# A change to a kernel

A Trainium2 kernel in raw Bass. Each change is traced through the code before it is run; then its result is given, and at the end why.

## The inputs

From the reference program:

~~~python
kernel_name = 'mk_gnn_resnorm_d2_gnn_r8_18dec5'
~~~

The reference program's inputs, by name, type and shape:

~~~text
x: float32 [12500, 16]
src: int32 [400000]
dst: int32 [400000]
edge_attr_16: float32 [400000, 16]
edge_type_8: int32 [400000]
L0_gnn_W_e: float32 [16, 256]
L0_gnn_b_e: float32 [256]
L0_gnn_bias: float32 [16]
L1_gnn_edge_emb: float32 [8, 256]
L1_gnn_w_ih: float32 [48, 16]
L1_gnn_w_hh: float32 [48, 16]
L1_gnn_b_ih: float32 [48]
L1_gnn_b_hh: float32 [48]
~~~

## The kernel

This version passes the check below. Parts that the changes do not touch are left out, as marked.

~~~python
import concourse.bass as bass
from concourse import mybir
P = 128
F = 16
K2 = F * F
ALU = mybir.AluOpType
ACT = mybir.ActivationFunctionType
AX = mybir.AxisListType
F32 = mybir.dt.float32
F32R = mybir.dt.float32r
I32 = mybir.dt.int32
U16 = mybir.dt.uint16
BF16 = mybir.dt.bfloat16
G = 25
START = [0, 8, 15, G]
NS = len(START) - 1
LN_AT = (0, 12, 34, 56, 78, 98)
N_LN = len(LN_AT) - 1
PICKED = [4, 5, 6, 7, 13, 14, 21, 22, 23, 24, 20]
H = ((10, 10), (11, 10))
HM = max(max(h) for h in H)
SCUT = [[[sum(p < START[j] for p in PICKED[:h]) for j in range(NS + 1)] for h in hs] for hs in H]
HCUT = [[(0, 5, h) for h in hs] for hs in H]
NH = 2
TURN = (10, 12)
RING = 4
FILL = (8, 8)
WARM = 10
FIRST_S = (8, 8)
S_AT, T_AT, R_AT = (4, 1), (5, 3), (6, 5)
GATHERED = [[[[g for g in range(START[j], START[j + 1]) if g not in PICKED[:h]] for j in range(NS)] for h in hs] for hs in H]
assert all(2 * n % RING == 0 and n >= max(hs) for n, hs in zip(TURN, H))
HALF_1 = 5
MADE_0 = (H[0][0], HALF_1)
FIRST_GATHERED = [[[g for g in range(START[j], START[j + 1]) if g not in PICKED[m:h[0]]] for j in range(NS)] for m, h in zip(MADE_0, H)]
FIRST_PAIRS = [(5, 6), (6, 8), (8, 10)] + ([(10, 11)] if H[1][0] == 11 else [])
assert all(c[1] == HALF_1 for c in HCUT[1])
SUMMED = [(0, 4), (4, 6), (6, 10), (10, 11)]
assert all(PICKED[t] == PICKED[a] + t - a for a, b in SUMMED for t in range(a, b))
PAIRS = [[[(t, min(t + 2, h)) for t in range(0, h, 2)] for h in hs] for hs in H]
AFTER_OWN = ([{3: 0, 5: 1, 6: 2, 7: 3, 8: 4, 12: 5, 13: 6}] * 2, [{5: 0, 6: 1, 9: 2, 10: 3, 11: 4, 12: 5}] * 2)
AFTER_SUMS = (10, 7)
AFTER_LAST = ([{1: 8, 2: 9}] * 2, [{1: 6, 2: 7, 3: 8, 4: 9}, {1: 7, 2: 8, 3: 9, 4: 10}])
SUB = 4
GPAD = -(-G // SUB) * SUB
WN = 32
TC, NG = 5, 20
CHUNKS = (0, 1, 4, 2, 3)
PER_ROW = 98
ROW_MUL, ROW_SHIFT = 2675, 17
NG_MUL, NG_SHIFT = 205, 12
NG_LAST = PER_ROW - (TC - 1) * NG
assert 0 < NG_LAST <= NG and NG_LAST % 2 == 0 and CHUNKS[0] != TC - 1 != CHUNKS[-1] and all(n * NG_MUL >> NG_SHIFT == n // NG for n in range(PER_ROW))
BLK = P * G
LOG_WN = 5
ROW = 8
N_WIN = SUB
SUB_OF = [g % SUB for g in range(G)]
SUB_COLS = [SUB_OF.count(s) for s in range(SUB)]
COLUMN = [sum(SUB_COLS[:SUB_OF[g]]) + SUB_OF[:g].count(SUB_OF[g]) for g in range(G)]
FIRST_POS = [min(g for g in range(G) if SUB_OF[g] == s) for s in range(SUB)]
LAST_POS = [max(g for g in range(G) if SUB_OF[g] == s) for s in range(SUB)]
def build(nc, x, src, src_pick, dst, dst_rows_in, ea, etype, W_e, b_e, bias, A_t, w_ihT, w_hhT, b_ih, b_hh, out):
    N, NB = x.shape[0], src.shape[0]
    T = A_t.shape[0] // F
    assert NB % 2 == 1 and NB <= P and T * F == P
    R = P
    C = PER_ROW
    assert C == LN_AT[-1] and C * R >= N
    assert all((b - a - 1) * (F + 1) + P <= 512 for a, b in zip(LN_AT, LN_AT[1:]))
    ZW = K2 + 1 + F
    ZS = ZW + 1
    NPAD = N + P
    assert NPAD >= C * R
    N_MAX = (N - 1) // WN + 1
    AGG1 = 32
    ROWS1 = AGG1 + F
    FULL, LEFT = divmod(N, PER_ROW)
    assert FULL == P - 1 and 0 < LEFT < PER_ROW and (N // 2) * ROW_MUL < 2 ** 24
    assert all((n // 2) * ROW_MUL >> ROW_SHIFT == n // PER_ROW for n in range(N))
    GB = 7
    GC, GW = 4 * F, P
    n_gate = C // (2 * GB)
    N_HT = -(-C // 4)
    HT_OF = [int(g % 5 in (1, 3)) for g in range(N_HT)]
    OUT = ((0, 3), (3, 5), (5, 7))
    EARLY = OUT[1][1]
    assert OUT[-1][1] == n_gate
    assert (GB - 1) * GC + GW <= 512 and n_gate * 2 * GB == C
    PB = 512
    ROW_SHARE = (0, 5, 10, 2 * GB)
    ROWS_AHEAD = 3
    assert ROWS_AHEAD * 2 * GB * P <= G * ZS and 2 * GB * P <= BLK and R == P
    h_dram = nc.dram_tensor("h_rows", [C * R, F], F32, kind="Internal").ap()
    span_dram = nc.dram_tensor("block_span", [NB, ROW], I32, kind="Internal").ap()
    mod_dram = nc.dram_tensor("src_mod_rows", [NB, HM * P], U16, kind="Internal").ap()
    grp_dram = nc.dram_tensor("src_grp", [NB, P * HM], I32, kind="Internal").ap()
    from contextlib import ExitStack
    with ExitStack() as ctx:
        def sb(name, shape, dt=F32):
            return ctx.enter_context(nc.sbuf_tensor(name, shape, dt))[tuple(slice(None) for _ in shape)]
        def ps(name, shape):
            return ctx.enter_context(nc.psum_tensor(name, shape, F32))[tuple(slice(None) for _ in shape)]
        def sem(name):
            return ctx.enter_context(nc.semaphore(name))
# ... lines 106 to 110 left out
        HALF = [max(c[j + 1] - c[j] for cs in HCUT for c in cs) for j in range(NH)]
        pick = [sb(f"pick{j}", [P, TC, HALF[j] * P], F32R) for j in range(NH)]
        dist = [sb(f"dist{j}", [P, max(HALF) * P], BF16) for j in range(2)]
        chunk_node_i = sb("chunk_node_i", [P, TC], I32)
        chunk_node = sb("chunk_node", [P, TC])
        table_p = [sb(f"table_{n}", [P, PER_ROW * F], F32R) for n in ("hi", "lo")]
        neg_node = sb("neg_node", [P, TC])
        one = sb("one", [P, 1])
        zero = sb("zero", [P, 1])
        grp = [sb(f"grp{b}", [P, HM], I32) for b in range(2)]
        grp_hot = sb("grp_hot", [P, HM, NG])
        cand = sb("cand", [P, RING, F, NG])
        xs = [z[0][b][:, :, K2 + 1:ZW] for b in range(2)], [
            m[:, G * ZS - 2 - G * F:G * ZS - 2].rearrange("p (g f) -> p g f", f=F) for m in z_mem]
        idx = [sb(f"idx{b}", [P, G], I32) for b in range(2)]
        dstb = [sb(f"dstb{b}", [P, GPAD], I32) for b in range(2)]
        eab = [sb(f"eab{b}", [P, G, F]) for b in range(2)]
        typ = [sb(f"typ{b}", [P, G], I32) for b in range(2)]
        table = sb("table", [P, PER_ROW * F])
        dst_mem = sb("dst_mem", [P, BLK])
        dst_rows = dst_mem[0:NB, :].bitcast(I32)
# ... lines 132 to 136 left out
        span = sb("span", [NB, ROW], I32)
        span_hi = sb("span_hi", [NB, SUB], I32)
        span_row = sb("span_row", [1, NB, ROW], I32)
        lo_i = dst_mem[:, 0:ROW * NB].bitcast(I32).rearrange("p (b c) -> p b c", c=ROW)
        lo_f = sb("lo_f", [P, NB, SUB])
        col_i = sb("col_i", [P, P], I32)
        col_f = sb("col_f", [P, P])
        ident = sb("ident", [P, P])
        sumS = sb("sumS", [P, 3 * P])
# ... lines 146 to 148 left out
        gate_w = sb("gate_w", [P, GW])
        bias_b = sb("bias_b", [R, F])
        ya, yb = (z_mem[1][0:R, k * C * F:(k + 1) * C * F].rearrange("r (c f) -> r c f", f=F) for k in range(2))
        rz = z_mem[1][0:R, 2 * C * F:4 * C * F].rearrange("r (c f) -> r c f", f=2 * F)
        h_pad = z_mem[1][0:R, 2 * C * F:4 * C * F].rearrange("r (c f) -> r c f", f=2 * F)
        st = [sb(f"st{k}", [R, C]) for k in range(4)]
        eps = sb("eps", [R, 1])
        w_sum = sb("w_sum", [P, 3])
        psM = ps("psM", [P, PB])
        psTR = ps("psTR", [P, PB])
        psT, psR = psTR[:, 0:3 * P], psTR[:, 3 * P:4 * P]
        psN = ps("psN", [P, RING, PB])
        psD = [ps(f"psD{b}", [P, PB]) for b in range(2)]
        coef = [[m[:, 0:G * F].rearrange("p (g n) -> p g n", n=F) for m in psD],
                [psD[0][:, b * G * T:(b + 1) * G * T].rearrange("p (g n) -> p g n", n=T) for b in range(2)]]
        rel = [psD[1 - b][:, PB - GPAD:PB] for b in range(2)]
        assert G * F <= PB - GPAD
        s_w = sem("s_w")
        s_zero = sem("s_zero")
        s_nz = sem("s_nz")
        s_n = sem("s_n")
        s_w0z = sem("s_w0z")
        s_const = sem("s_const")
        s_sr = sem("s_sr")
        s_mod = sem("s_mod")
        s_modd = sem("s_modd")
# ... lines 175 to 216 left out
        L = []
# ... lines 218 to 234 left out
        def gates(g):
            j = g % 2 * 2
            return psN[0:R, j:j + 2, 0:GB * GC].rearrange("r j (c k) -> r j c k", k=GC)
        def ln_cols(g):
            return slice(LN_AT[g], LN_AT[g + 1])
        gate_rows = [z_mem[0][:, n * 2 * GB * P:(n + 1) * 2 * GB * P] for n in range(ROWS_AHEAD)] + [dst_mem[:, 0:2 * GB * P]]
        def rows_of_gate(g, n):
            c0, c1 = ROW_SHARE[n], ROW_SHARE[n + 1]
            to = gate_rows[g % len(gate_rows)][:, c0 * P:c1 * P].rearrange("p (c r) -> p c r", r=P)
            return to, nodeT[:, 0:C * P].rearrange("p (r c) -> p c r", c=C)[:, g * 2 * GB + c0:g * 2 * GB + c1, :]
        def gate_cols(g0, g1):
            return slice(g0 * 2 * GB, g1 * 2 * GB)
        def cols(t, c):
            return t[:, c:c + C * (R - 1) + 1:C]
        def rows_at(t, c0, c1):
            return t[0:2 * F, 0:C * R].rearrange("p (r c) -> p c r", c=C)[:, c0:c1, :]
        def chunk(t, c):
            g = NG if c < TC - 1 else NG_LAST
            return t[:, c * NG * F:(c * NG + g) * F].rearrange("p (f g) -> p f g", g=g)
        def table_parts(t, order):
            whole = (TC - 1) * NG * F
            return (t[:, 0:whole].rearrange(f"p (c {order}) -> p c f g", c=TC - 1, f=F),
                    t[:, whole:PER_ROW * F].rearrange(f"p ({order}) -> p f g", f=F))
        def load_table(eng, rows):
            p16 = FULL // 16 * 16
            for a, b in ((0, p16), (p16, FULL)):
                eng.dma_start(table[a:b, :],
                              rows[a * PER_ROW:b * PER_ROW, :].rearrange("(p s) f -> p (s f)", s=PER_ROW)).then_inc(s_tab, 16)
            eng.dma_start(table[FULL:P, 0:LEFT * F],
                          rows[FULL * PER_ROW:N, :].rearrange("(p s) f -> p (s f)", s=LEFT)).then_inc(s_tab, 16)
        def got_of(k, buf, j, r):
            return 16 * (len(GATHERED[k][buf][j]) * (r + 1) + (len(FIRST_GATHERED[k][j]) - len(GATHERED[k][0][j]) if buf == 0 else 0))
        def ahead(k, buf, r):
            return sum(H[k]) * r + buf * H[k][0]
        def picked_of(k, buf, r, n):
            return ahead(k, buf, r) + H[k][1] + n
        def cand_of(k, buf, r, n):
            return ahead(k, buf, r) + RING + n
        def for_each_block(eng, first_body, body):
            n = (NB - 3) // 2
            first_body()
            body(1, 1, 0)
            with eng.Fori(1, n) as i:
                for b in range(2):
                    body(2 * i + b, b, i)
            for b in range(2 * n, NB):
                body(b, b % 2, b // 2)
        def windows_of(eng, b):
            _, (n_win,) = nc.values_load_multi_w_load_instructions(
                span_row[0:1, bass.ds(b, 1), N_WIN:N_WIN + 1].rearrange("p a b -> p (a b)"), [eng.engine], min_val=0,
                max_val=N_MAX, skip_runtime_bounds_check_because="a count, worked out from the destinations")
            return n_win
        def counter(eng, name):
            at = eng.alloc_register(name)
            eng.reg_mov(at, 0)
            return at
        def for_each_window(eng, n_win, extra, body):
            with eng.Fori(1, n_win) as q:
                x = eng.snap(extra, min_val=0, max_val=NB * N_MAX)
                body(x, q)
                eng.reg_mov(extra, x + 1)
        block = ctx.enter_context(nc.Block())
        @block.sync
        def _(sp):
            def store_nodes(rows, tile, cs, s):
                p16 = FULL // 16 * 16
                for a, b in ((0, p16), (p16, FULL)):
                    sp.dma_start(rows[a * C:b * C, :].rearrange("(r c) f -> r c f", c=C)[:, cs, :], tile[a:b, cs, :]).then_inc(s, 16)
                if cs.start < LEFT:
                    c1 = min(cs.stop, LEFT)
                    sp.dma_start(rows[FULL * C + cs.start:FULL * C + c1, :].rearrange("(r c) f -> r c f", r=1),
                                 tile[FULL:P, cs.start:c1, :]).then_inc(s, 16)
            def load_idx(k, b, buf):
                sp.dma_start(idx[buf][:], src[bass.ds(b, 1), :].rearrange("a (p g) -> (a p) g", p=P)).then_inc(L[k]["idx"][buf], 16)
            def load(k, b, buf):
                s = L[k]["inp"][buf]
                sp.dma_start(dstb[buf][:], dst[bass.ds(b, 1), :].rearrange("a (p g) -> (a p) g", p=P)).then_inc(s, 16)
                if k == 0:
                    sp.dma_start(eab[buf][:].rearrange("p g f -> p (g f)"),
                                 ea[bass.ds(b, 1), :].rearrange("a (p n) -> (a p) n", p=P)).then_inc(s, 16)
                else:
                    sp.dma_start(typ[buf][:], etype[bass.ds(b, 1), :].rearrange("a (p g) -> (a p) g", p=P)).then_inc(s, 16)
            def load_half(k, b, buf, j):
                at = slice(HCUT[k][buf][j] * P, HCUT[k][buf][j + 1] * P)
                sp.dma_start(src_mod[buf][:, at], mod_dram[bass.ds(b, 1), at].rearrange("a n -> (a n)")
                             .partition_broadcast(P)).then_inc(L[k]["src"][buf][j], 16)
            def load_grp(k, b, buf):
                sp.dma_start(grp[buf][:], grp_dram[bass.ds(b, 1), :]
                             .rearrange("a (p t) -> (a p) t", p=P)).then_inc(L[k]["grp"][buf], 16)
            def load_first():
                at = slice(HALF_1 * P, H[1][0] * P)
                sp.dma_start(src_mod[0][:, at], mod_dram[0:1, at].rearrange("a n -> (a n)").partition_broadcast(P)).then_inc(s_first, 16)
                sp.dma_start(grp[0][:], grp_dram[0:1, :].rearrange("a (p t) -> (a p) t", p=P)).then_inc(s_first, 16)
            def load_src(k, b, buf):
                for j in range(NH):
                    load_half(k, b, buf, j)
                load_grp(k, b, buf)
            def edge_loads(k):
                l = L[k]
                def more(b, buf, r):
                    def half(j):
                        sp.wait_ge(l["pick_act"], TC * (NH * b + j + 1) + 1)
                        sp.sem_inc(s_loads)
                        load_half(k, b + 2, buf, j)
# ... lines 339 to 341 left out
                    load_grp(k, b + 2, buf)
                    sp.wait_ge(l["rel"], b + 1)
                    sp.wait_ge(l["coef"], b + 1)
                    sp.sem_inc(s_loads)
                    load(k, b + 2, buf)
# ... lines 347 to 411 left out
        N_TAB = 48
        N_W = 11 * 16
# ... lines 414 to 417 left out
                def body(b, buf, r, first=False):
                    pool.wait_ge(l["idx"][buf], 16 * (r + 1))
                    pool.wait_ge(l["free"], b + 1)
                    pool.sem_inc(s_turn)
                    n = 0
                    for j in range(NS):
                        for g in (FIRST_GATHERED[k] if first else GATHERED[k][buf])[j]:
                            if not first:
                                if n in AFTER_OWN[k][buf]:
                                    pool.wait_ge(l["picked"], picked_of(k, buf, r, AFTER_OWN[k][buf][n] + 1))
                                    pool.sem_inc(s_turn)
                                if n in AFTER_LAST[k][buf]:
                                    pool.wait_ge(l["picked"], picked_of(k, 1 - buf, r - 1 + buf, AFTER_LAST[k][buf][n] + 1))
                                    pool.sem_inc(s_turn)
                                if n == AFTER_SUMS[k]:
                                    pool.wait_ge(l["mm"], b)
                                    pool.sem_inc(s_turn)
                            n += 1
                            pool.indirect_dma_start(
                                xs[k][buf][:, g, :], None, table,
                                bass.IndirectOffsetOnAxis(ap=idx[buf][:, g:g + 1], axis=0),
                            ).then_inc(l["got"][buf][j], 16)
# ... lines 440 to 461 left out
            def copy_rows(g):
                if g >= len(gate_rows):
                    pool.wait_ge(s_g, g - len(gate_rows) + 1)
                pool.tensor_copy(*rows_of_gate(g, 2)).then_inc(s_row[2], 1)
# ... lines 466 to 477 left out
        def _(act):
            def evacuate(k):
                l = L[k]
                extra = counter(act, f"act_extra{k}")
                def sums_to_rows(tp, tS, w):
                    act.wait_ge(tp, w + 1)
                    if k == 0:
                        act.copy(sumT[:].rearrange("p a b -> p (a b)"), psT).then_inc(tS, 1)
                    else:
                        act.copy(sumT[:, 0, :], psT[:, 0:P]).then_inc(tS, 1)
                def pick_half(b, buf, r, j):
                    n, lo, hi = TC * (NH * b + j), HCUT[k][buf][j] * P, HCUT[k][buf][j + 1] * P
                    def distances(*turns):
                        for i in turns:
                            if i == 0 and isinstance(b, int) and b == 0:
                                act.wait_ge(s_first, 32)
                            elif i == 0:
                                act.wait_ge(l["src"][buf][j], 16 * (r + buf))
                            c = CHUNKS[i]
                            act.wait_ge(l["pick_act"], n + i)
                            act.activation(dist[(TC * j + i) % 2][:, 0:hi - lo], src_mod[buf][:, lo:hi],
                                           ACT.Abs, bias=neg_node[:, c:c + 1]).then_inc(l["dist"], 1)
                    def picks(*turns):
                        for i in turns:
                            if i == 0:
                                act.wait_ge(l["picked"], picked_of(k, 1 - buf, r - 1 + buf, HCUT[k][1 - buf][j + 1]))
                            act.wait_ge(l["dist"], n + i + 1)
                            act.activation(pick[j][:, CHUNKS[i], 0:hi - lo], dist[(TC * j + i) % 2][:, 0:hi - lo], ACT.Relu,
                                           bias=one[:, 0:1], scale=-1.0).then_inc(l["pick_act"], 1)
                    return distances, picks
                def whole_half(b, buf, r, j):
                    distances, picks = pick_half(b, buf, r, j)
                    for turns in ((0, 1), (2, 3), (4,)):
                        distances(*turns)
                        picks(*turns)
                def copy_coef(b, buf, r):
                    act.wait_ge(l["inp"][buf], 32 * (r + 1))
                    act.wait_ge(l["z"], NS * b)
                    act.wait_ge(l["match"], b)
                    act.copy(coef[0][buf], eab[buf][:]).then_inc(l["coef"], 1)
                def sums_to_sbuf(mS):
                    W = ZW if k == 0 else P
                    act.copy(sumS[:, 0:W], psM[:, 0:W]).then_inc(mS, 1)
                def first_sums(b):
                    act.wait_ge(l["mm"], b + 1)
                    sums_to_sbuf(l["mS"])
                def first_rows(b):
                    sums_to_rows(l["tp"], l["tS"], b)
                def sums_of_windows(n_win):
                    def window(x, q):
                        act.wait_ge(l["mm_x"], x + 2)
                        sums_to_sbuf(l["mS_x"])
                        sums_to_rows(l["tp_x"], l["tS_x"], x)
                    with act.If(n_win > 1):
                        for_each_window(act, n_win, extra, window)
                def begin():
                    if k == 0:
                        copy_coef(0, 0, 0)
                        whole_half(1, 1, 0, 0)
                    else:
                        whole_half(0, 0, 0, 1)
                def first_body():
                    if k == 1:
                        whole_half(1, 1, 0, 0)
                    whole_half(1, 1, 0, 1)
                    if k == 0:
                        copy_coef(1, 1, 0)
                        act.wait_ge(s_meta, 1)
                    whole_half(2, 0, 1, 0)
                    n_win = windows_of(act, 0)
                    first_sums(0)
                    first_rows(0)
                    if k == 0:
                        copy_coef(2, 0, 1)
                    sums_of_windows(n_win)
                def body(b, buf, r):
                    more1 = not (isinstance(b, int) and b + 1 >= NB)
                    more2 = not (isinstance(b, int) and b + 2 >= NB)
                    n_win = windows_of(act, b)
                    if k == 0:
                        if more1:
                            whole_half(b + 1, 1 - buf, r + buf, 1)
                        if more2:
                            distances, picks = pick_half(b + 2, buf, r + 1, 0)
                            distances(0, 1)
                        first_sums(b)
                        if more2:
                            picks(0, 1)
                        first_rows(b)
                        if more2:
                            copy_coef(b + 2, buf, r + 1)
                    else:
                        if more1:
                            distances, picks = pick_half(b + 1, 1 - buf, r + buf, 1)
                            distances(0, 1)
                            picks(0, 1)
                        first_sums(b)
                        if more1:
                            distances(2, 3)
                            picks(2, 3)
                        first_rows(b)
                        if more1:
                            distances(4)
                            picks(4)
                        if more2:
                            distances, picks = pick_half(b + 2, buf, r + 1, 0)
                            distances(0, 1)
                            picks(0, 1)
                    if more2:
                        distances(2, 3)
                        picks(2, 3)
                        distances(4)
                        picks(4)
                    sums_of_windows(n_win)
                return begin, lambda: for_each_block(act, first_body, body)
            def h_to_rows():
                for g in range(N_HT):
                    if HT_OF[g] == 0:
                        c0, c1 = 4 * g, min(4 * g + 4, C)
                        act.wait_ge(s_ht, g + 1)
                        act.copy(rows_at(nodeT, c0, c1), psN[0:2 * F, (g + 1) % 4, 0:(c1 - c0) * R].rearrange("p (c r) -> p c r", r=R)).then_inc(s_hc[0], 1)
            act.wait_ge(s_init, 1)
            load_table(act, x)
            act.wait_ge(s_zero, 1)
            act.copy(nodeT[:], zero[:, 0:1].to_broadcast([P, NPAD])).then_inc(s_nz, 1)
            act.wait_ge(s_tab, N_TAB)
            for rows, hi in zip(table_parts(table, "g f"), table_parts(table_p[0], "f g")):
                ins = act.copy(hi, rows)
            ins.then_inc(s_hi, 1)
            act.wait_ge(s_node, 1)
            begin, blocks_of = evacuate(0)
# ... lines 609 to 612 left out
            def roots(summed, n, cs, done):
                act.wait_ge(summed, n)
                act.activation(st[2][:, cs], st[1][:, cs], ACT.Sqrt, bias=eps[:, 0:1], scale=1.0 / F).then_inc(done, 1)
# ... lines 616 to 626 left out
            def squares(g):
                act.wait_ge(s_var1, g + 1)
                act.activation(ya[:, gate_cols(g, g + 1), :], yb[:, gate_cols(g, g + 1), :], ACT.Square).then_inc(s_sq1, 1)
            def sigmoids(g):
                cs = gate_cols(g, g + 1)
                act.wait_ge(s_g, g + 1)
                act.activation(rz[:, cs, :].rearrange("r (j c) k -> r j c k", j=2), gates(g)[:, :, :, 0:2 * F],
                               ACT.Sigmoid).then_inc(s_sig, 1)
            def copy_rows(g):
                if g >= len(gate_rows):
                    act.wait_ge(s_g, g - len(gate_rows) + 1)
                act.copy(*rows_of_gate(g, 1)).then_inc(s_row[1], 1)
            act.wait_ge(s_agg[1], 1)
            for g in range(ROWS_AHEAD):
# ... lines 641 to 656 left out
        def _(pe):
            def sums(k):
                l = L[k]
                extra = counter(pe, f"pe_extra{k}")
                W = ZW if k == 0 else P
                def bank(buf, t):
                    return (TURN[k] * buf + t) % RING
                def pick_rows(b, buf, r, t):
                    j = max(j for j in range(NH) if HCUT[k][buf][j] <= t)
                    at = (t - HCUT[k][buf][j]) * P
                    if t >= RING:
                        pe.wait_ge(l["cand"], cand_of(k, buf, r, t - RING + 1))
                    else:
                        last = max(u for u in range(H[k][1 - buf]) if (u - t - TURN[k]) % RING == 0)
                        pe.wait_ge(l["cand"], cand_of(k, 1 - buf, r - 1 + buf, last + 1))
                    for i, c in enumerate(CHUNKS):
                        if at == 0:
                            pe.wait_ge(l["pick_act"], TC * (NH * b + j) + i + 2)
                        rows = psN[:, bank(buf, t), 0:NG * F].rearrange("p (f g) -> p f g", g=NG)
                        for part in range(2):
                            cells = chunk(table_p[part], c)
                            mm = pe.matmul(rows[:, :, 0:cells.shape[2]], pick[j][:, c, at:at + P], cells,
                                           start=(i == 0 and part == 0), stop=(i == TC - 1 and part == 1))
                    mm.then_inc(l["picked"], 1)
                def flush_transposes(tp):
                    if k == 0:
                        for c in range(2):
                            pe.transpose(psT[:, c * P:c * P + P], sumS[:, c * P:c * P + P], ident[:])
                        pe.transpose(psT[:, 2 * P:3 * P], sumS[:, 2 * P:3 * P], ident[:]).then_inc(tp, 1)
                    else:
                        pe.transpose(psT[:, 0:P], sumS[:, 0:P], ident[:]).then_inc(tp, 1)
                def flush_result(res):
                    if k == 0:
                        for c in range(2):
                            pe.matmul(psR[:, 0:P], W0[:, c, :], sumT[:, c, :], start=(c == 0), stop=False)
                        pe.matmul(psR[:, 0:P], W0[:, 2, :], sumT[:, 2, :], start=False, stop=True).then_inc(res, 1)
                    else:
                        pe.matmul(psR[:, 0:P], A1[:], sumT[:, 0, :], start=True, stop=True).then_inc(res, 1)
                def first_transposes(b):
                    pe.wait_ge(l["mS"], b + 1)
                    pe.wait_ge(l["acc"], SUB * b + 1)
                    flush_transposes(l["tp"])
                def first_result(b):
                    pe.wait_ge(l["tS"], b + 1)
                    flush_result(l["res"])
                def sum_block(buf, mm_done, steps_of=None):
                    for g in range(G):
                        s = SUB_OF[g]
                        if steps_of is not None and g in START:
                            pe.wait_ge(l["z"], NS * (steps_of + 1) + START.index(g) + 1)
                        mm = pe.matmul(psM[s * WN:(s + 1) * WN, 0:W], onehot[buf][:, g, :], z[k][buf][:, g, 0:W],
                                       start=(g == FIRST_POS[s]), stop=(g == LAST_POS[s]))
                    mm.then_inc(mm_done, 1)
                def keep_busy():
                    pe.wait_ge(l["cand"], cand_of(k, 0, (NB - 1) // 2, H[k][0]))
                    fill(FILL[k])
                def fill(n):
                    for i in range(n):
                        pe.matmul(psN[:, 0, 0:NG * F], table_p[0][:, i * P:(i + 1) * P], table_p[0][:, 0:NG * F], start=True, stop=True)
                def sums_of_windows(b, buf, n_win):
                    def window(x, q):
                        pe.wait_ge(l["match_x"], x + 1)
                        sum_block(buf, l["mm_x"])
                        pe.wait_ge(l["mS_x"], x + 1)
                        pe.wait_ge(l["acc"], SUB * b + SUB + 1)
                        pe.wait_ge(l["acc_x"], SUB * x + 1)
                        flush_transposes(l["tp_x"])
                        pe.wait_ge(l["tS_x"], x + 1)
                        flush_result(l["res_x"])
                        pe.wait_ge(l["acc_x"], SUB * x + SUB + 1)
                    with pe.If(n_win > 1):
                        for_each_window(pe, n_win, extra, window)
                    pe.sem_inc(l["free"], 1)
                def first_body():
# ... lines 731 to 737 left out
                    n_win = windows_of(pe, 0)
                    pe.wait_ge(l["match"], 1)
                    pe.wait_ge(l["z"], 2 * NS)
                    sum_block(0, l["mm"])
                    for t in range(FIRST_S[k], H[k][1]):
# ... lines 743 to 746 left out
                def body(b, buf, r):
                    more1 = not (isinstance(b, int) and b + 1 >= NB)
                    n_win = windows_of(pe, b)
                    if not more1:
                        keep_busy()
                    for t in range(H[k][1 - buf]):
                        if more1:
                            pick_rows(b + 1, 1 - buf, r + buf, t)
                        if t == S_AT[k]:
                            pe.wait_ge(l["match"], b + 1)
                            if more1:
                                pe.wait_ge(l["z"], NS * (b + 1) + NS)
                                sum_block(buf, l["mm"])
                            else:
                                sum_block(buf, l["mm"], b)
                        if t == T_AT[k]:
                            first_transposes(b)
                        if t == R_AT[k]:
                            first_result(b)
                            sums_of_windows(b, buf, n_win)
# ... lines 767 to 772 left out
            for g in range(N_LN):
                if g >= 4:
                    pe.wait_ge(s_nm, g - 3)
                for i in range(LN_AT[g + 1] - LN_AT[g]):
                    t = pe.transpose(psN[0:R, g % 4, i * (F + 1):i * (F + 1) + P], cols(nodeT, LN_AT[g] + i), ident[:])
                t.then_inc(s_nt, 1)
            for g in range(N_HT):
                pe.wait_ge(s_hs, 1 + max(n for n in range(N_LN) if LN_AT[n] <= min(4 * g + 4, C) - 1))
                if g >= 4:
                    pe.wait_ge(s_hc[HT_OF[g - 4]], HT_OF[:g - 3].count(HT_OF[g - 4]))
                else:
                    pe.wait_ge(s_nm, (N_LN if g == 3 else g + 2))
                for c in range(4 * g, min(4 * g + 4, C)):
                    t = pe.transpose(psN[0:2 * F, (g + 1) % 4, (c - 4 * g) * R:(c - 4 * g + 1) * R],
# ... lines 787 to 804 left out
        def _(dve):
            steps = [0]
            def step(ins):
                steps[0] += 1
                ins.then_inc(s_v, 1)
                dve.wait_ge(s_v, steps[0])
            def bc(t, n):
                return t.unsqueeze(2).to_broadcast([t.shape[0], t.shape[1], n])
            def split_table(k):
                whole = table if k == 0 else h[:].rearrange("r c f -> r (c f)")
                if k == 0:
                    dve.wait_ge(s_hi, 1)
                else:
                    for rows, hi in zip(table_parts(whole, "g f"), table_parts(table_p[0], "f g")):
                        step(dve.tensor_copy(hi, rows))
                for rows, hi, rest in zip(table_parts(whole, "g f"), table_parts(table_p[0], "f g"), table_parts(table_p[1], "f g")):
                    step(dve.tensor_tensor(rest, rows, hi, ALU.subtract))
                dve.sem_inc(s_split, 1)
            def aggregate(k):
# ... lines 824 to 827 left out
                extra = counter(dve, f"dve_extra{k}")
                def add_run(res, acc, w, s):
                    if s == 0:
                        dve.wait_ge(res, w + 1)
                    dve.wait_ge(acc, SUB * w + s + 1)
                    v = nodeT[p0:p1, bass.ds(dve.snap(at[s], min_val=0, max_val=N - 1), WN)]
                    return dve.tensor_tensor(v, v, psR[p0:p1, s * WN:(s + 1) * WN], ALU.add).then_inc(acc, 1)
                def group_hot(b, buf, r):
                    if isinstance(b, int) and b == 0:
                        dve.wait_ge(s_first, 32)
                    else:
                        dve.wait_ge(l["grp"][buf], 16 * (r + buf))
                    dve.tensor_tensor(grp_hot[:, 0:H[k][buf], :], col_f[:, 0:NG].unsqueeze(1).to_broadcast([P, H[k][buf], NG]),
                                      bc(grp[buf][:, 0:H[k][buf]], NG), ALU.is_equal).then_inc(l["hot_g"], 1)
                def select(b, buf, r, t0, t1):
                    m, a = t1 - t0, (TURN[k] * buf + t0) % RING
                    g0, g1 = next(g for g in SUMMED if g[0] <= t0 < g[1])
                    dve.wait_ge(l["sel"], ahead(k, buf, r) + g0)
                    dve.wait_ge(l["hot_g"], b + 1)
                    dve.wait_ge(l["picked"], picked_of(k, buf, r, t1))
                    dve.tensor_tensor(
                        cand[:, t0 - g0:t1 - g0], psN[:, a:a + m, 0:NG * F].rearrange("p m (f g) -> p m f g", g=NG),
                        grp_hot[:, t0:t1, :].unsqueeze(2).to_broadcast([P, m, F, NG]), ALU.mult).then_inc(l["cand"], m)
                    if t1 == g1:
                        t0 = max(g0, MADE_0[k]) if isinstance(b, int) and b == 0 else g0
                        dve.wait_ge(l["cand"], cand_of(k, buf, r, t1))
                        dve.tensor_reduce(xs[k][buf][:, PICKED[t0]:PICKED[t1 - 1] + 1, :], cand[:, t0 - g0:t1 - g0],
                                          AX.X, ALU.add).then_inc(l["sel"], t1 - t0)
                def relative(b, buf, r):
                    dve.wait_ge(l["inp"][buf], 32 * (r + 1))
                    dve.tensor_tensor(rel[buf].rearrange("p (m s) -> p m s", s=SUB), dstb[buf][:].rearrange("p (m s) -> p m s", s=SUB),
                                      lo_f[:, bass.ds(b, 1), :].to_broadcast([P, GPAD // SUB, SUB]), ALU.subtract).then_inc(l["rel"], 1)
                def match(buf):
                    return dve.tensor_tensor(onehot[buf][:], col_f[:, 0:WN].unsqueeze(1).to_broadcast([P, G, WN]),
                                             bc(rel[buf][:, 0:G], WN), ALU.is_equal)
                def match_block(b, buf, r):
                    relative(b, buf, r)
                    if k == 1:
                        dve.tensor_tensor(coef[1][buf], col_f[:, 0:T].unsqueeze(1).to_broadcast([P, G, T]),
                                          bc(typ[buf], T), ALU.is_equal).then_inc(l["coef"], 1)
                    dve.wait_ge(l["rel"], b + 1)
                    match(buf).then_inc(l["match"], 1)
                def outer(b, buf, r, j):
                    cs, m = slice(START[j], START[j + 1]), START[j + 1] - START[j]
                    dve.wait_ge(l["got"][buf][j], got_of(k, buf, j, r))
                    dve.wait_ge(l["sel"], ahead(k, buf, r) + SCUT[k][buf][j + 1])
                    dve.wait_ge(l["coef"], b + 1)
                    dve.tensor_tensor(
                        z[k][buf][:, cs, 0:n * F].rearrange("p g (k i) -> p g k i", i=F),
                        coef[k][buf][:, cs, :].unsqueeze(3).to_broadcast([P, m, n, F]),
                        xs[k][buf][:, cs, :].unsqueeze(2).to_broadcast([P, m, n, F]), ALU.mult).then_inc(l["z"], 1)
                def load_windows(b):
                    _, vals = nc.values_load_multi_w_load_instructions(
                        span_row[0:1, bass.ds(b, 1), 0:N_WIN + 1].rearrange("p a b -> p (a b)"), [dve.engine], min_val=0,
                        max_val=N, skip_runtime_bounds_check_because="nodes and a count, all worked out from the destinations")
                    return vals[0:SUB], vals[N_WIN]
                def rows_of_windows(b, buf, lo, n_win):
                    def window(x, q):
                        dve.tensor_scalar(rel[buf], rel[buf], float(WN), None, ALU.subtract).then_inc(l["rel_x"], 1)
                        dve.wait_ge(l["mm"], b + 1)
                        dve.wait_ge(l["mm_x"], x + 1)
                        dve.wait_ge(l["rel_x"], x + 1)
                        match(buf).then_inc(l["match_x"], 1)
                        dve.wait_ge(l["acc"], SUB * b + SUB + 1)
                        for s in range(SUB):
                            dve.reg_mov(at[s], lo[s] + q * WN)
                            add_run(l["res_x"], l["acc_x"], x, s)
                        dve.wait_ge(l["acc_x"], SUB * x + SUB + 1)
                    for s in range(SUB):
                        dve.reg_mov(at[s], lo[s])
                        add_run(l["res"], l["acc"], b, s)
                    with dve.If(n_win > 1):
                        for_each_window(dve, n_win, extra, window)
                def first_body():
                    def selects(*pairs):
                        for n in pairs:
                            select(1, 1, 0, *PAIRS[k][1][n])
                    if k == 0:
                        group_hot(1, 1, 0)
                        outer(0, 0, 0, 0)
                        before_blocks()
                        selects(0)
                        match_block(0, 0, 0)
                        outer(0, 0, 0, 1)
                        selects(1)
                    else:
                        group_hot(0, 0, 0)
                        split_table(1)
                        match_block(0, 0, 0)
# ... lines 917 to 940 left out
                def body(b, buf, r):
                    more1 = not (isinstance(b, int) and b + 1 >= NB)
                    more2 = not (isinstance(b, int) and b + 2 >= NB)
                    nxt = (b + 1, 1 - buf, r + buf)
                    def selects(*pairs):
                        if more1:
                            for n in pairs:
                                select(*nxt, *PAIRS[k][1 - buf][n])
                    outer(b, buf, r, 2)
                    if not more1:
                        vals = load_windows(b)
                        if k == 0:
                            before_change()
                    if not (k == 0 and isinstance(b, int) and b == 1):
                        selects(0)
                    if more1:
                        match_block(*nxt)
                    selects(1)
                    if more1:
                        outer(*nxt, 0)
                    selects(2)
                    if k == 0 and more1:
                        outer(*nxt, 1)
                    rows_of_windows(b, buf, *(load_windows(b) if more1 else vals))
                    if not more1:
                        dve.wait_ge(l["acc"], SUB * NB + 1)
                        dve.sem_inc(s_agg[k], 1)
                        if k == 0:
                            centre_x()
                    if k == 1 and more1:
                        outer(*nxt, 1)
                    selects(*range(3, len(PAIRS[k][1 - buf])))
                    if more2:
                        group_hot(b + 2, buf, r + 1)
                for_each_block(dve, first_body, body)
            def centre(cs):
                step(dve.tensor_reduce(st[0][:, cs], ya[:, cs, :], AX.X, ALU.add))
                step(dve.scalar_tensor_tensor(yb[:, cs, :], bc(st[0][:, cs], F), -1.0 / F, ya[:, cs, :], ALU.mult, ALU.add))
            def sum_squares(cs):
                step(dve.tensor_reduce(st[1][:, cs], ya[:, cs, :], AX.X, ALU.add))
            def scale(cs):
                step(dve.tensor_tensor(yb[:, cs, :], yb[:, cs, :], bc(st[3][:, cs], F), ALU.mult))
# ... lines 983 to 988 left out
                dve.sem_inc(l["cand"], cand_of(k, 0, 0, MADE_0[k]))
# ... lines 990 to 993 left out
                dve.sem_inc(l["acc"], 1)
# ... lines 995 to 1042 left out
            def before_blocks():
                dve.wait_ge(s_spr, 32)
                dve.wait_ge(s_w, N_W)
                step(dve.tensor_reduce(w_sum[:], W0[:, :, 0:F], AX.X, ALU.add))
                step(dve.scalar_tensor_tensor(W0[:, :, 0:F], bc(w_sum[:], F), -1.0 / F, W0[:, :, 0:F], ALU.mult, ALU.add))
                step(dve.tensor_copy(lo_f[:], lo_i[:, :, 0:SUB]))
                dve.sem_inc(s_meta, 1)
                dve.wait_ge(s_nz, 1)
            def before_change():
                step(dve.memset(h_pad[:, :, F:2 * F], 0.0))
                step(dve.memset(h_pad[:, :, F:F + 2], 1.0))
                dve.wait_ge(s_w, N_W)
                step(dve.tensor_tensor(h[:], table[:].rearrange("r (c f) -> r c f", f=F), bias_b[:].unsqueeze(1).to_broadcast([R, C, F]), ALU.add))
            def centre_x():
                step(dve.tensor_reduce(st[0][:], h[:], AX.X, ALU.add))
                step(dve.scalar_tensor_tensor(h[:], bc(st[0][:], F), -1.0 / F, h[:], ALU.mult, ALU.add))
            aggregate(0)
            def sum_rows(g):
                dve.wait_ge(s_sq, g + 1)
                sum_squares(ln_cols(g))
                dve.sem_inc(s_sum, 1)
            def normalise(g):
                cs = ln_cols(g)
                dve.wait_ge(s_a, g + 1)
                step(dve.reciprocal(st[3][:, cs], st[2][:, cs]))
                scale(cs)
                dve.sem_inc(s_h, 1)
            def mean_rows(g):
                dve.wait_ge(s_nt, g + 1)
                cs = ln_cols(g)
                v = psN[0:R, g % 4, 0:(cs.stop - cs.start) * (F + 1)].rearrange("r (c f) -> r c f", f=F + 1)
                step(dve.tensor_scalar(st[0][:, cs], v[:, :, F], 1.0, None, ALU.max))
                step(dve.reciprocal(st[0][:, cs], st[0][:, cs]))
                step(dve.tensor_tensor(ya[:, cs, :], v[:, :, 0:F], bc(st[0][:, cs], F), ALU.mult))
                dve.sem_inc(s_nm, 1)
                if g == N_LN - 1:
                    step(dve.tensor_tensor(yb[:, cs, :], ya[:, cs, :], h[:, cs, :], ALU.add))
                    dve.sem_inc(s_var, 1)
# ... lines 1081 to 1087 left out
            for g in range(N_HT):
                if HT_OF[g] == 1:
                    c0, c1 = 4 * g, min(4 * g + 4, C)
                    dve.wait_ge(s_ht, g + 1)
                    dve.tensor_copy(rows_at(nodeT, c0, c1), psN[0:2 * F, (g + 1) % 4, 0:(c1 - c0) * R].rearrange("p (c r) -> p c r", r=R)).then_inc(s_hc[1], 1)
            dve.wait_ge(s_hh, N_LN)
            aggregate(1)
            def plus_h(g):
                cs = gate_cols(g, g + 1)
                dve.wait_ge(s_n, g + 1)
                step(dve.tensor_tensor(rz[:, cs, 0:F], ya[:, cs, :], h[:, cs, :], ALU.add))
            def new_rows(g):
                cs = gate_cols(g, g + 1)
                dve.wait_ge(s_u, g + 1)
                step(dve.tensor_tensor(ya[:, cs, :], rz[:, cs, 0:F], yb[:, cs, :], ALU.add))
                centre(cs)
                dve.sem_inc(s_var1, 1)
            def sum_new(g):
                dve.wait_ge(s_sq1, g + 1)
                sum_squares(gate_cols(g, g + 1))
                dve.sem_inc(s_sum1, 1)
            def rows_out(n):
                scale(gate_cols(*OUT[n]))
                dve.sem_inc(s_out, 1)
            def inverse(n, cs):
                dve.wait_ge(s_a1, n)
                step(dve.reciprocal(st[3][:, cs], st[2][:, cs]))
            def copy_rows(g):
                if g >= len(gate_rows):
                    dve.wait_ge(s_g, g - len(gate_rows) + 1)
                dve.tensor_copy(*rows_of_gate(g, 0)).then_inc(s_row[0], 1)
# ... lines 1119 to 1142 left out
_INS = ["x", "src", "src_pick", "dst", "dst_rows", "edge_attr_16", "edge_type_8", "W_e", "b_e", "bias", "A_t", "w_ihT", "w_hhT", "b_ih", "b_hh"]
def kernel(x, src, dst, edge_attr_16, edge_type_8, L0_gnn_W_e, L0_gnn_b_e, L0_gnn_bias, L1_gnn_edge_emb,
# ... lines 1145 to 1149 left out
    def blocks(a, columns):
        a = np.asarray(a)
        a = a.reshape(-1, G, P, *a.shape[1:])[:, columns].swapaxes(1, 2)
        return a.reshape(len(a), -1)
# ... lines 1154 to 1165 left out
    for name in _INS:
        a = np.ascontiguousarray(given[name])
        arrays[f"in_{name}"] = a
        args.append(nc.dram_tensor(f"in_{name}", a.shape, mybir.dt.from_np(a.dtype), kind="ExternalInput").ap())
    args.append(nc.dram_tensor("out_0", x.shape, F32, kind="ExternalOutput").ap())
# ... lines 1171 to 1174 left out
~~~

## The check

Each version is built for the chip and then run in the instruction-level simulator with its race detector on. The run must end, and the outputs must be finite and agree with the reference within bounds. A version can fail by a data race, a semaphore race, a deadlock, NaN or inf, wrong values, a read of memory that it has not written, or a refusal by the build. The simulator fills memory that was never written with NaN and refuses most reads of bytes that still belong to an earlier tile.

## Change 1, to the kernel above

~~~diff
--- before.py
+++ after.py
@@ -22,8 +22,9 @@
 SCUT = [[[sum(p < START[j] for p in PICKED[:h]) for j in range(NS + 1)] for h in hs] for hs in H]
 HCUT = [[(0, 5, h) for h in hs] for hs in H]
 NH = 2
-TURN = (10, 12)
-RING = 4
+RING = 6
+TURN = (12, 12)
+N_CAND = 4
 FILL = (8, 8)
 WARM = 10
 FIRST_S = (8, 8)
@@ -119,7 +120,7 @@
         zero = sb("zero", [P, 1])
         grp = [sb(f"grp{b}", [P, HM], I32) for b in range(2)]
         grp_hot = sb("grp_hot", [P, HM, NG])
-        cand = sb("cand", [P, RING, F, NG])
+        cand = sb("cand", [P, N_CAND, F, NG])
         xs = [z[0][b][:, :, K2 + 1:ZW] for b in range(2)], [
             m[:, G * ZS - 2 - G * F:G * ZS - 2].rearrange("p (g f) -> p g f", f=F) for m in z_mem]
         idx = [sb(f"idx{b}", [P, G], I32) for b in range(2)]
@@ -155,14 +156,13 @@
         eps = sb("eps", [R, 1])
         w_sum = sb("w_sum", [P, 3])
         psM = ps("psM", [P, PB])
-        psTR = ps("psTR", [P, PB])
-        psT, psR = psTR[:, 0:3 * P], psTR[:, 3 * P:4 * P]
+        psT, psR = psM[:, 0:3 * P], psM[:, 3 * P:4 * P]
         psN = ps("psN", [P, RING, PB])
-        psD = [ps(f"psD{b}", [P, PB]) for b in range(2)]
-        coef = [[m[:, 0:G * F].rearrange("p (g n) -> p g n", n=F) for m in psD],
-                [psD[0][:, b * G * T:(b + 1) * G * T].rearrange("p (g n) -> p g n", n=T) for b in range(2)]]
-        rel = [psD[1 - b][:, PB - GPAD:PB] for b in range(2)]
-        assert G * F <= PB - GPAD
+        psD = ps("psD", [P, PB])
+        coef = [[psD[:, 0:G * F].rearrange("p (g n) -> p g n", n=F)] * 2,
+                [psD[:, b * G * T:(b + 1) * G * T].rearrange("p (g n) -> p g n", n=T) for b in range(2)]]
+        rel = [psD[:, PB - (b + 1) * GPAD:PB - b * GPAD] for b in range(2)]
+        assert ZW <= 3 * P and max(G * F, 2 * G * T) <= PB - 2 * GPAD
         s_w = sem("s_w")
         s_zero = sem("s_zero")
         s_nz = sem("s_nz")
@@ -510,11 +510,6 @@
                     for turns in ((0, 1), (2, 3), (4,)):
                         distances(*turns)
                         picks(*turns)
-                def copy_coef(b, buf, r):
-                    act.wait_ge(l["inp"][buf], 32 * (r + 1))
-                    act.wait_ge(l["z"], NS * b)
-                    act.wait_ge(l["match"], b)
-                    act.copy(coef[0][buf], eab[buf][:]).then_inc(l["coef"], 1)
                 def sums_to_sbuf(mS):
                     W = ZW if k == 0 else P
                     act.copy(sumS[:, 0:W], psM[:, 0:W]).then_inc(mS, 1)
@@ -532,7 +527,6 @@
                         for_each_window(act, n_win, extra, window)
                 def begin():
                     if k == 0:
-                        copy_coef(0, 0, 0)
                         whole_half(1, 1, 0, 0)
                     else:
                         whole_half(0, 0, 0, 1)
@@ -541,14 +535,11 @@
                         whole_half(1, 1, 0, 0)
                     whole_half(1, 1, 0, 1)
                     if k == 0:
-                        copy_coef(1, 1, 0)
                         act.wait_ge(s_meta, 1)
                     whole_half(2, 0, 1, 0)
                     n_win = windows_of(act, 0)
                     first_sums(0)
                     first_rows(0)
-                    if k == 0:
-                        copy_coef(2, 0, 1)
                     sums_of_windows(n_win)
                 def body(b, buf, r):
                     more1 = not (isinstance(b, int) and b + 1 >= NB)
@@ -564,8 +555,6 @@
                         if more2:
                             picks(0, 1)
                         first_rows(b)
-                        if more2:
-                            copy_coef(b + 2, buf, r + 1)
                     else:
                         if more1:
                             distances, picks = pick_half(b + 1, 1 - buf, r + buf, 1)
@@ -715,10 +704,10 @@
                         pe.matmul(psN[:, 0, 0:NG * F], table_p[0][:, i * P:(i + 1) * P], table_p[0][:, 0:NG * F], start=True, stop=True)
                 def sums_of_windows(b, buf, n_win):
                     def window(x, q):
+                        pe.wait_ge(l["acc"], SUB * b + SUB + 1)
                         pe.wait_ge(l["match_x"], x + 1)
                         sum_block(buf, l["mm_x"])
                         pe.wait_ge(l["mS_x"], x + 1)
-                        pe.wait_ge(l["acc"], SUB * b + SUB + 1)
                         pe.wait_ge(l["acc_x"], SUB * x + 1)
                         flush_transposes(l["tp_x"])
                         pe.wait_ge(l["tS_x"], x + 1)
@@ -753,6 +742,7 @@
                         if more1:
                             pick_rows(b + 1, 1 - buf, r + buf, t)
                         if t == S_AT[k]:
+                            pe.wait_ge(l["acc"], SUB * b + 1)
                             pe.wait_ge(l["match"], b + 1)
                             if more1:
                                 pe.wait_ge(l["z"], NS * (b + 1) + NS)
@@ -860,9 +850,15 @@
                 def match(buf):
                     return dve.tensor_tensor(onehot[buf][:], col_f[:, 0:WN].unsqueeze(1).to_broadcast([P, G, WN]),
                                              bc(rel[buf][:, 0:G], WN), ALU.is_equal)
+                def coefficients(b, buf):
+                    dve.wait_ge(l["z"], NS * (b + 1))
+                    dve.tensor_copy(coef[0][buf], eab[buf][:]).then_inc(l["coef"], 1)
                 def match_block(b, buf, r):
                     relative(b, buf, r)
-                    if k == 1:
+                    if k == 0:
+                        if not (isinstance(b, int) and b == 0):
+                            coefficients(b, buf)
+                    else:
                         dve.tensor_tensor(coef[1][buf], col_f[:, 0:T].unsqueeze(1).to_broadcast([P, G, T]),
                                           bc(typ[buf], T), ALU.is_equal).then_inc(l["coef"], 1)
                     dve.wait_ge(l["rel"], b + 1)
@@ -904,6 +900,8 @@
                             select(1, 1, 0, *PAIRS[k][1][n])
                     if k == 0:
                         group_hot(1, 1, 0)
+                        dve.wait_ge(l["inp"][0], 32)
+                        coefficients(0, 0)
                         outer(0, 0, 0, 0)
                         before_blocks()
                         selects(0)
~~~

### Trace

1. Hunks in order.
 - Constants: `RING` 4 to 6, `TURN` (10, 12) to (12, 12), new `N_CAND = 4`.
 - `cand` takes `N_CAND` instead of `RING`.
 - PSUM: `psTR` goes and `psT`, `psR` become columns 0:384 and 384:512 of `psM`; `psN` becomes six banks; the two `psD` tiles become one, with `coef[0]` single and both `rel` at the tail.
 - ACT: `copy_coef` and its four calls go.
 - PE `window`: the `acc` wait moves ahead of `sum_block`.
 - PE `body`: a wait `acc >= SUB*b+1` is added before `sum_block`.
 - DVE: `coefficients` replaces `copy_coef`, called in `match_block` for k = 0, b > 0, and once in `first_body` for block 0.

2. PSUM space. Before: psM 1, psTR 1, psN 4, psD 2. After: psM 1, psN 6, psD 1, which is 8 banks of 2 KiB. In `psD`, k = 0 uses 0:400 and k = 1 uses two runs of 200, also 0:400. GPAD = 28, so `rel[1]` is 456:484 and `rel[0]` 484:512. The new assert reads 400 <= 456 and ZW = 273 <= 384. It builds as far as printed.

3. Ring mapping. `bank` is (12*buf + t) % 6 = t % 6. The assert holds: 24 % 6 = 0, 12 >= 11. `select` takes `psN[:, a:a + m]` with a = t0 % 6. The even pairs give a = 0, 2, 4 with m at most 2, so slices end by 6. `FIRST_PAIRS` give a = 5 (m 1), 0, 2 and 4 (m 1). No slice wraps.

4. Does PE overwrite a bank before DVE has read it? For t >= 6 the previous user is t-6 and the wait is `cand_of(..., t - RING + 1)`. For t < 6 the previous user is the largest u congruent to t mod 6 in the previous block: with H = 10, t = 0..5 gives u = 6, 7, 8, 9, 4, 5. With H = 11, t = 4 gives u = 10. `last` computes exactly those.

5. Offset check. `cand_of` now adds 6, and the printed initial `dve.sem_inc(l["cand"], cand_of(k, 0, 0, MADE_0[k]))` uses the same function: 16 for k = 0, 11 for k = 1. For k = 1, block 0, t = 5 now falls in the `t < RING` branch: r-1+buf = -1, so -21 + 11 + 6 + 6 = 2, already met. t = 10 needs 6 + 5 = 11, also met. Banks 5, 0, 1, 2, 3, 4 are all distinct there.

6. `cand` holds four rows. SUMMED groups are at most four long and are indexed by `t0 - g0`, so the highest end is 4. The reuse wait on `sel` is unchanged. Closed.

7. Phase change into k = 1: t = 6 writes bank 0, which the transposes of h had used. ACT copies those banks in `h_to_rows`, raising `s_hc[0]`. The Trainium skill gives ScalarE strict FIFO order. DVE makes its copies before `aggregate(1)`, and the table for these picks is split after them. Some PE lines here are left out, and the ACT side rests on them.

8. psT over psM. PE sums columns 0:273, ACT copies them to `sumS` (`mS`), and `first_transposes` waits `mS` before overwriting. ACT copies psT after `tp`; `flush_result` waits `tS`. DVE reads psR after `res`. Each handoff in the bank is ordered.

9. Does the next `sum_block` clash with DVE reading psR in the same bank? The skill says any two engines on one bank and quadrant collide even at disjoint columns. `acc` starts at 1 (`dve.sem_inc(l["acc"], 1)`), each block adds four; `acc >= 4b+1` means blocks 0..b-1 were added. In body(1) that is 5, in body(2) 9. For extra windows the wait is 4b+5, block b's own rows, and each window ends on `acc_x >= SUB*x+SUB+1`. The last block passes the same wait through `t == S_AT`. Closed.

10. `first_body` of PE has no new wait. For k = 0 nothing precedes in psM on the printed lines; for k = 1 it waits `z >= 2*NS`, whose increments DVE issues after it waited for all of phase 0's `acc`. Any preamble users of `psM` are left out.

11. Accumulation bits. Per the skill a start matmul clears the bank's bits in the quadrants it writes. `flush_result` starts only after the block's sums are finished and copied, and the next `sum_block` starts each quadrant with `FIRST_POS`. No two groups are open together in one quadrant.

12. Does the added `acc` wait close a cycle? In DVE body(b-1), `rows_of_windows(b-1)` precedes selects 3 and 4 of block b. For b > 1, where there is a next block to pick, PE body(b) has already waited at t = 0 for u = 6 of block b, which is select 3, later than those rows. There the new wait asks for nothing later. For k = 1 S_AT = 1 comes after t = 0, the same holds. In windows DVE issues its `add_run` calls before entering the loop, so PE waiting `acc` before `match_x` is satisfied.

13. `coefficients(b)` waits `z >= NS*(b+1)`. The base of z: PE's first sum waits 2*NS for block 0, and the last block waits NS*(b+1)+1 for its first part, so z starts at NS. Block 0 needs 3, met. In body(b) the call for b+1 needs NS*(b+2), all of block b; `outer(b, buf, r, 2)` is issued before `match_block(*nxt)`. Thus the single coef buffer is not rewritten under a reader, and a middle block does not hang.

14. Block 1's call lies in the omitted part of DVE `first_body`. It needs `outer(0, 0, 0, 2)` first. That order cannot be read from the printed lines; it stays a small risk of a hang.

15. Who supplies `eab`? `relative` waits `inp >= 32*(r+1)` just before; block 0 has its own `inp` wait of 32. SP reloads `eab` only after `coef >= b+1`, still incremented once per block. `load` moves no earlier than the `rel` wait beside it. Closed.

16. Removed ACT waits on `inp`, `z` and `match`. ACT reads of `psM` still wait `mm`, of `psT` wait `tp`, of `src_mod` wait `src` or `s_first`, and `windows_of` keeps `s_meta`. ACT no longer touches `psD`, and PE never does on the printed lines, so DVE owns it alone. That also removes the collision that merging coef and rel would have caused.

17. Operand legality. `tensor_copy` writes fp32 to PSUM, allowed for VectorE. `outer` has one PSUM input (`coef`) and one SBUF input (`xs`); `select` likewise. `onehot[1-buf]` rewriting follows the earlier `res` wait of block b-1 on DVE, which implies its sums are done.

18. Weighing: no printed line gives a failure. The riskiest new access is the next block's sum into psM while DVE may read psR there; `pe.wait_ge(l["acc"], SUB * b + 1)` closes it. The remaining doubt is the unprinted first-body order and preamble use of psM. The forecast is a pass.

Verdict before the run: it passes the check (chance of passing: 80 in 100).

### Result

The version passed the check. It also gave the right result on a Trainium2 chip.

## Why change 1 passed

A near version failed with a data race:

~~~text
PsumBankConflict: PSUM bank conflict (core 0): Activation WRITE(psN) and the earlier PE WRITE(psN) both use PSUM bank 3, partitions 0-31, and nothing orders them: the earlier instruction is PE instruction #30 and engine Activation is only synchronized with PE instructions through #20.
Prior Instruction I-2459 :  PE Matmult out=[dt.float32@psN_set+1024:[[3072, 128], [1, 320]]] in=[dt.float32r@table_lo_set+960:[[1568, 128], [1, 320]], dt.float32r@pick0_set+2176:[[3200, 128], [1, 128]]] start_tensor_calc=False stop_tensor_calc=True tile_size=(128, 128) tile_position=(0, 0)  update:S[l0_picked]++1
[cut]
~~~

From that version to this one (the hunks that bear on the fault; 2 others are left out):

~~~diff
--- before.py
+++ after.py
@@ -160,17 +160,8 @@
         psN = ps("psN", [P, RING, PB])
         psD = ps("psD", [P, PB])
-        RUN = NG * F
-        assert ZW <= 3 * P and all((START[j + 1] - START[j]) * F <= PB - RUN for j in range(NS))
-        def coef_of(k, buf, j):
-            n = F if k == 0 else T
-            if k == 0 and buf == 1:
-                m = psN[:, j, RUN:RUN + (START[j + 1] - START[j]) * n]
-            else:
-                at = buf * G * n if k == 1 else 0
-                m = psD[:, at + START[j] * n:at + START[j + 1] * n]
-            return m.rearrange("p (g n) -> p g n", n=n)
-        types = [psD[:, b * G * T:(b + 1) * G * T].rearrange("p (g n) -> p g n", n=T) for b in range(2)]
+        coef = [[psD[:, 0:G * F].rearrange("p (g n) -> p g n", n=F)] * 2,
+                [psD[:, b * G * T:(b + 1) * G * T].rearrange("p (g n) -> p g n", n=T) for b in range(2)]]
         rel = [psD[:, PB - (b + 1) * GPAD:PB - b * GPAD] for b in range(2)]
-        assert max(G * F, 2 * G * T) <= PB - 2 * GPAD
+        assert ZW <= 3 * P and max(G * F, 2 * G * T) <= PB - 2 * GPAD
         s_w = sem("s_w")
         s_zero = sem("s_zero")
@@ -520,14 +511,4 @@
                         distances(*turns)
                         picks(*turns)
-                def copy_coef(b, buf, r):
-                    act.wait_ge(l["inp"][buf], 32 * (r + 1))
-                    act.wait_ge(l["z"], NS * b)
-                    act.wait_ge(l["match"], b)
-                    if buf == 0:
-                        act.copy(psD[:, 0:G * F].rearrange("p (g n) -> p g n", n=F), eab[buf][:]).then_inc(l["coef"], 1)
-                    else:
-                        for j in range(NS):
-                            ins = act.copy(coef_of(k, buf, j), eab[buf][:, START[j]:START[j + 1], :])
-                        ins.then_inc(l["coef"], 1)
                 def sums_to_sbuf(mS):
                     W = ZW if k == 0 else P
@@ -547,5 +528,4 @@
                 def begin():
                     if k == 0:
-                        copy_coef(0, 0, 0)
                         whole_half(1, 1, 0, 0)
                     else:
@@ -556,5 +536,4 @@
                     whole_half(1, 1, 0, 1)
                     if k == 0:
-                        copy_coef(1, 1, 0)
                         act.wait_ge(s_meta, 1)
                     whole_half(2, 0, 1, 0)
@@ -562,6 +541,4 @@
                     first_sums(0)
                     first_rows(0)
-                    if k == 0:
-                        copy_coef(2, 0, 1)
                     sums_of_windows(n_win)
                 def body(b, buf, r):
@@ -579,6 +556,4 @@
                             picks(0, 1)
                         first_rows(b)
-                        if more2:
-                            copy_coef(b + 2, buf, r + 1)
                     else:
                         if more1:
@@ -875,8 +851,14 @@
                     return dve.tensor_tensor(onehot[buf][:], col_f[:, 0:WN].unsqueeze(1).to_broadcast([P, G, WN]),
                                              bc(rel[buf][:, 0:G], WN), ALU.is_equal)
+                def coefficients(b, buf):
+                    dve.wait_ge(l["z"], NS * (b + 1))
+                    dve.tensor_copy(coef[0][buf], eab[buf][:]).then_inc(l["coef"], 1)
                 def match_block(b, buf, r):
                     relative(b, buf, r)
-                    if k == 1:
-                        dve.tensor_tensor(types[buf], col_f[:, 0:T].unsqueeze(1).to_broadcast([P, G, T]),
+                    if k == 0:
+                        if not (isinstance(b, int) and b == 0):
+                            coefficients(b, buf)
+                    else:
+                        dve.tensor_tensor(coef[1][buf], col_f[:, 0:T].unsqueeze(1).to_broadcast([P, G, T]),
                                           bc(typ[buf], T), ALU.is_equal).then_inc(l["coef"], 1)
                     dve.wait_ge(l["rel"], b + 1)
@@ -889,5 +871,5 @@
                     dve.tensor_tensor(
                         z[k][buf][:, cs, 0:n * F].rearrange("p g (k i) -> p g k i", i=F),
-                        coef_of(k, buf, j).unsqueeze(3).to_broadcast([P, m, n, F]),
+                        coef[k][buf][:, cs, :].unsqueeze(3).to_broadcast([P, m, n, F]),
                         xs[k][buf][:, cs, :].unsqueeze(2).to_broadcast([P, m, n, F]), ALU.mult).then_inc(l["z"], 1)
                 def load_windows(b):
@@ -919,4 +901,6 @@
                     if k == 0:
                         group_hot(1, 1, 0)
+                        dve.wait_ge(l["inp"][0], 32)
+                        coefficients(0, 0)
                         outer(0, 0, 0, 0)
                         before_blocks()
~~~

Coefficients and picked rows could most easily have met in one PSUM bank. In the passing version `coef[0]` and both `rel` views lie in `psD`. VectorE alone writes it: `dve.tensor_copy(coef[0][buf], eab[buf][:]).then_inc(l["coef"], 1)`, the `rel` subtraction and the k = 1 compare. No printed ScalarE or TensorE line touches `psD`. The single buffer is kept from early overwriting by `dve.wait_ge(l["z"], NS * (b + 1))`.

The near version put the odd blocks' k = 0 coefficients (`buf == 1`) in `psN[:, j, RUN:...]`, the tail of banks that PE fills with picks, and ScalarE wrote them in `copy_coef` after waiting only on `inp`, `z` and `match`. None of those covers the latest pick. The message shows that: ScalarE's write to psN against PE matmul #30, bank 3, with ScalarE synchronized only through #20. The matmul writes 320 columns and the copy starts after them, so bytes are disjoint; the rule, from the message and the PSUM page, is bank and quadrant, not address. Removing `copy_coef` leaves no printed ScalarE access to those banks during the k = 0 picks.

The other new sharing, `psT` and `psR` inside `psM`, is ordered by `mS`, `tp`, `tS`, `res`, in extra windows by the moved `acc` wait and `acc_x`, and by the added `pe.wait_ge(l["acc"], SUB * b + 1)`.

The trace in hindsight. The forecast was right. Step 16 decided who uses `psD`, where the coefficients lie in this version: "DVE owns it alone". Steps 8 and 9 closed the sharing of `psM`, step 13 the single coefficient buffer.
Recounted: eight banks; `rel` at 456 and 484; `coef` ends at 400; `last` gives 6, 7, 8, 9, 4, 5; the start value of `cand` is 16 and 11; the block 0 wait is 2. All agree.

Steps 10 and 14 left doubts on omitted lines: preamble use of `psM` and the order in `first_body`. The pass settles both for the simulator, and the reported chip run gave the right result. Step 7 also rested partly on left-out lines, and step 13 inferred the starting value of `z`.

To carry over. When PSUM tiles are merged to free banks, list every engine that reads or writes each merged bank, disjoint columns included, and find the wait that orders each pair; moving a write to the engine that already owns the bank removes the pair.
